# A change to a kernel

A Trainium2 kernel in raw Bass. Each change is traced through the code before it is run; then its result is given, and at the end why.

## The inputs

The reference program's inputs, by name, type and shape:

~~~text
x: float32 [2, 1024, 256]
ctx_768: float32 [2, 64, 192]
L0_xattn_Wq: float32 [256, 256]
L0_xattn_bq: float32 [256]
L0_xattn_Wk: float32 [192, 256]
L0_xattn_bk: float32 [256]
L0_xattn_Wv: float32 [192, 256]
L0_xattn_bv: float32 [256]
L0_xattn_W1: float32 [256, 512]
L0_xattn_b1: float32 [512]
L0_xattn_W2: float32 [512, 256]
L0_xattn_b2: float32 [256]
L0_ffn_wi: float32 [1024, 256]
L0_ffn_bi: float32 [1024]
L0_ffn_wo: float32 [256, 1024]
L0_ffn_bo: float32 [256]
L0_ffn_lora_A: float32 [8, 16, 256]
L0_ffn_lora_B: float32 [8, 1024, 16]
L0_ffn_gate_w: float32 [8, 256]
L0_ffn_gate_b: float32 [8]
L1_xattn_Wq: float32 [256, 256]
L1_xattn_bq: float32 [256]
L1_xattn_Wk: float32 [192, 256]
L1_xattn_bk: float32 [256]
L1_xattn_Wv: float32 [192, 256]
L1_xattn_bv: float32 [256]
L1_ffn_weight: float32 [256, 256]
L1_ffn_disha: float32 [64, 256]
~~~

## The kernel

This version passes the check below. Parts that the changes do not touch are left out, as marked.

~~~python
import numpy as np
import concourse.bass as bass
import concourse.mybir as mybir
F32 = mybir.dt.float32
F32R = mybir.dt.float32r
U32 = mybir.dt.uint32
ALU = mybir.AluOpType
ACT = mybir.ActivationFunctionType
AX = mybir.AxisListType
P = 128
BATCH, SEQ, D = 2, 1024, 256
KEYS, DC = 64, 192
# ... lines 13 to 15 left out
DFF, EXPERTS, RANK = 1024, 8, 16
T = 256
NT = T // P
NBLK = BATCH * SEQ // T
BPB = SEQ // T
KC = D // P
# ... lines 22 to 25 left out
NF1 = F1 // P
NFF = DFF // P
GA = EXPERTS * RANK + EXPERTS
# ... lines 29 to 32 left out
NDF = NFF // 2
NDH = NF1 // 2
# ... lines 35 to 37 left out
WIDTHS = {"wq": KC * D, "ga": KC * GA, "w1": KC * F1, "w2": NF1 * D, "lb": DFF, "wi": KC * DFF, "wo": NFF * D}
CHUNKS = {"wq": KC, "ga": KC, "w1": KC, "w2": NF1, "lb": 1, "wi": KC, "wo": NFF}
HIGH_ORDER = ["wq", "w1", "w2", "wi", "ga", "lb", "wo"]
GW = 2 * KEYS + D
SY = KEYS + D
SCORE, LINEAR = (0, D), (KEYS, 0)
FIRST = [("ident", P), ("cols", 20), ("kmask", 8), ("pmask", 2)]
# ... lines 45 to 48 left out
def build(nc, io):
    sb = lambda name, shape, dt=F32: nc.alloc_sbuf_tensor(name, [shape[0], int(np.prod(shape[1:]))], dt)
# ... lines 51 to 55 left out
    def r3(t, a, lo=0, hi=None, rows=P):
        v = t[0:rows, lo:hi] if hi is not None else t[0:rows, lo:]
        return v.rearrange("p (a n) -> p a n", a=a)
    def pair(name, a, width):
        return tuple(r3(sb(f"{name}_{hl}", [P, width], F32R), a) for hl in "hl")
    def here():
        return -(-nc.sbuf_base // 32) * 32
    def over(name, shape, dt, offset):
        return nc.alloc_sbuf_tensor_at(name, [shape[0], int(np.prod(shape[1:]))], dt, offset=offset)
# ... lines 65 to 69 left out
    HH, HL, R1 = r3(hid_h, NFF), r3(hid_l, NFF), r3(r1, NFF)
    XTC = pair("xtc", KC, KC * T)
    AT = pair("at", 2, 2 * T)
    ET = pair("et", 1, P)
    ET_END = pair("et_end", 1, P)
    x2, x3, x4 = (sb(n, [P, NT * D]) for n in ("x2", "x3", "x4"))
    X2, X3, X4 = (r3(t, NT) for t in (x2, x3, x4))
    room_end = nc.sbuf_base
    XTF = pair("xtf", KC, KC * T)
    am = sb("am", [P, 3 * T])
    xn2 = sb("xn2", [P, NT * D])
    wh, wl, raw = {}, {}, {}
    for n, width in WIDTHS.items():
        wh[n] = sb(n + "_h", [P, width], F32R)
        at = here()
# ... lines 85 to 88 left out
    def views(t, parts):
        out, at = {}, 0
# ... lines 91 to 95 left out
    kept = sb("kept", [P, sum(n for _, n in KEPT)])
    ident, cols, kmask, pmask = (views(first, FIRST)[n] for n, _ in FIRST)
    ones_pair, b2row, gbrow, eid = (views(kept, KEPT)[n] for n, _ in KEPT)
# ... lines 99 to 113 stand in the diff
    v1 = sb("v1", [P, BATCH * D])
    v1t = sb("v1t", [P, BATCH * D])
    late = sb("late", [P, 2 * D])
    avg = sb("avg", [P, 1])
    y = sb("y", [P, NT * D])
    Y = r3(y, NT)
    gb = sb("gb", [P, BATCH * KEYS])
    xin, xr, xmid, xg, xn1 = (sb(n, [P, NT * D]) for n in ("xin", "xr", "xmid", "xg", "xn1"))
    XIN, XMID, XG = r3(xin, NT), r3(xmid, NT), r3(xg, NT)
    XN = {j: r3(t, NT) for j, t in ((1, xn1), (2, xn2))}
    XTA = pair("xta", KC, KC * T)
    QU = pair("qu", KC, KC * T)
    OA = pair("oa", KC, KC * T)
# ... lines 127 to 130 left out
    HS, HS32 = (r3(hs_h, NF1), r3(hs_l, NF1)), r3(hs32, NF1)
# ... lines 132 to 139 left out
    lnst = {j: (sb(f"st{j}", [P, NT * 6]), sb(f"mv{j}", [P, NT * 2]), sb(f"ve{j}", [P, NT]), sb(f"nm{j}", [P, NT]),
# ... lines 141 to 146 left out
    SC1 = r3(sc1, NT)
    mx1, sum1, rec1 = (sb(n, [P, NT]) for n in ("mx1", "sum1", "rec1"))
# ... lines 149 to 167 left out
    psT, psI, psS, psP = (nc.alloc_psum_tensor(n, [P, 1024], F32) for n in ("psT", "psI", "psS", "psP"))
    T_, I_, S_, P_ = (lambda k, t=t: t[:, 512 * k:512 * k + 512] for t in (psT, psI, psS, psP))
    BANKS = (I_(0), I_(1), S_(0), S_(1))
    TURN, SCORES, ETS = (T_(0), S_(0)), (T_(1), S_(1)), (ET, ET_END)
    as32 = lambda ap: ap.bitcast(F32)
    x_v = io["x"].rearrange("(b p t) d -> b p t d", p=P, t=NT)
    out_v = io["out"].rearrange("(b p t) d -> b p t d", p=P, t=NT)
    S = sem
    block = nc.Block()
    with block:
        @block.sync
        def _(sp):
# ... lines 180 to 232 left out
        def _(pe):
            mm = nc.tensor.matmul
            def three(out, lhs, rhs, chunks, passes=range(3), start=True, stop=True, **kw):
                n = len(chunks)
                for q in passes:
                    a, b = ((0, 0), (1, 0), (0, 1))[q]
                    for k, c in enumerate(chunks):
# ... lines 240 to 245 stand in the diff
                return lambda a, c: halves[a][:, c, lo:lo + n]
            def transposes(j, b, bank):
                for t in range(NT):
                    pe.wait_ge(S(f"ln{j}_xh"), b * NT + t + 1)
                    for c in range(KC):
                        last = nc.tensor.transpose(bank[:, c * T + t * P:c * T + (t + 1) * P],
                                                   XN[j][:, t, c * P:(c + 1) * P], ident)
                last.then_inc(S(f"ln{j}_T"), 1)
            def split_in(j, b):
                pe.wait_ge(S(f"ln{j}_l"), b + 1)
# ... lines 256 to 267 stand in the diff
                    if b % BPB == 0:
                        pe.wait_ge(S(f"kb{b // BPB}"), 1)
                    if b > 0:
                        pe.wait_ge(S("hs"), b * NDH)
# ... lines 272 to 283 left out
            def a_scores(b, d):
# ... lines 285 to 297 left out
            def a_attend(b, m):
# ... lines 299 to 301 left out
                at = b // BPB * D
                for d in (2 * m, 2 * m + 1):
                    pe.wait_ge(S("ex"), b * DPAIRS + d + 1)
                    for c in (2 * d, 2 * d + 1):
                        rows = slice(PW * (c % GPC), PW * (c % GPC) + PW)
                        mm(P_(m)[rows, 0:T], v0[:, at + c * PW:at + (c + 1) * PW], EX[:, c, :], start=True, stop=True)
                        last = mm(P_(m)[rows, T:2 * T], ones_pair, EX[:, c, :], start=True, stop=True)
                last.then_inc(S("pv"), 1)
            def a_hidden(b, u):
# ... lines 311 to 340 stand in the diff
                    if b == 0:
                        pe.wait_ge(S("lo_wp"), 2)
                        pe.wait_ge(S("lo_w"), 3)
                    else:
                        pe.wait_ge(S("x2"), b * NT)
                if bank is None:
                    bank = I_(u % 2)
# ... lines 348 to 352 left out
            def f_lora(b, u, which, signal, bank=None):
                bank = I_(u % 2) if bank is None else bank
# ... lines 355 to 360 left out
            def f_first(b, u, bank=None):
                if u == 0:
                    if b == 0:
                        pe.wait_ge(S("lo_w"), 5)
                    pe.wait_ge(S("atl"), b + 1)
                f_lora(b, u, 0, "first_ps", bank)
# ... lines 367 to 380 stand in the diff
                    pe.wait_ge(S("z"), b * NT)
                for t in range(NT):
# ... lines 383 to 386 left out
            def folded_weights(b):
                return lambda a, c: GWS[a][:, c, b // BPB * KEYS:b // BPB * KEYS + SY]
            def c_scores(b, t):
                if t == 0:
# ... lines 391 to 398 stand in the diff
                pe.wait_ge(S("ex1"), b + 1)
                nc.tensor.transpose(T_(1)[:, 0:P], sc1[:, :], ident).then_inc(S("ex1T"), 1)
            def c_attend(b):
                if b == 0:
                    pe.wait_ge(S("vv_l"), 2)
                pe.wait_ge(S("el"), b + 1)
                at = b // BPB * 2
# ... lines 406 to 410 left out
            def fold_turn():
                pe.wait_ge(S("g_in"), BATCH)
                pe.wait_ge(S("v1"), 1)
                for b in range(BATCH):
                    for c in range(KC):
                        last = nc.tensor.transpose(T_(0)[:, (b * KC + c) * P:(b * KC + c + 1) * P],
                                                   v1[:, b * D + c * P:b * D + (c + 1) * P], ident)
                last.then_inc(S("v1t_ps"), 1)
# ... lines 419 to 425 stand in the diff
                last.then_inc(S("gw_mean"), 1)
            def fold_values():
                pe.wait_ge(S("v1t"), 1)
                pe.wait_ge(S("gw"), 1)
                for b in range(BATCH):
                    for c in range(KC):
                        last = mm(T_(0)[:, b * D:(b + 1) * D], v1t[:, (b * KC + c) * P:(b * KC + c + 1) * P],
                                  GWR[:, c, KEYS:KEYS + D], start=c == 0, stop=c == KC - 1)
                last.then_inc(S("vw_ps"), 1)
# ... lines 435 to 476 left out
            def last_f_out(b):
                for a, c, signal in ((0, 0, "hidh"), (0, 1, None), (1, 0, "hidl")):
                    for t in range(NT):
                        for f in range(NFF):
                            if signal and t == 0 and f % 2 == 0:
                                pe.wait_ge(S(signal), b * NDF + f // 2 + 1)
                            last = mm(P_(t)[:, 0:D], (HH, HL)[a][:, f, t * P:(t + 1) * P],
                                      (WH, WL)[c]["wo"][:, f, :], start=a == 0 and c == 0 and f == 0,
# ... lines 485 to 504 stand in the diff
                for t in range(NT):
                    pe.wait_ge(S("x2"), b * NT + t + 1)
# ... lines 507 to 515 left out
                at = b // BPB * 2
                for t in range(NT):
                    pe.wait_ge(S("el"), b + t + 1)
                    for q, (x, y_) in enumerate(((0, 0), (1, 0), (0, 1))):
                        last = mm(P_(t), ETS[t][x][0:KEYS, 0, :], VV[y_][0:KEYS, at:at + 2, :], start=q == 0, stop=q == 2)
# ... lines 521 to 550 stand in the diff
                if C_:
                    c_attend(c)
# ... lines 553 to 575 stand in the diff
                    a_row_scores(h, 0)
                if A_:
                    a_out(a)
                if F_:
                    f_out(f, 0)
# ... lines 581 to 587 stand in the diff
                    values1()
                if A_:
                    transposes(2, a, T_(1))
# ... lines 591 to 597 stand in the diff
                    f_gate(a, h)
# ... lines 599 to 604 stand in the diff
                        c_turn(f)
                    f_base(a, 0)
# ... lines 607 to 623 stand in the diff
            end(NBLK - 1)
        @block.scalar
        def _(act):
            A = nc.scalar.activation
# ... lines 628 to 632 left out
            def high(j, b, dst, bank):
                act.wait_ge(S(f"ln{j}_T"), b + 1)
                A(dst[0], bank.rearrange("p (c n) -> p c n", c=KC), ACT.Identity).then_inc(S(f"ln{j}_h"), 1)
            def queries(b):
                act.wait_ge(S("q_ps"), b + 1)
                for m in range(KC):
                    A(QU[0][:, m, :], P_(0)[:, m * T:(m + 1) * T], ACT.Identity,
                      bias=cols[:, BQ + m:BQ + m + 1]).then_inc(S("qh"), 1)
# ... lines 641 to 644 left out
            def exps(b, d):
                act.wait_ge(S("sc"), b * DPAIRS + d + 1)
                A(EX[:, 2 * d:2 * d + 2, :], S_(d % 2).rearrange("p (k n) -> p k n", k=2), ACT.Exp,
                  scale=SCALE).then_inc(S("ex"), 1)
            def attended(b, m):
                act.wait_ge(S("o32"), b * KC + m + 1)
                A(OA[0][:, m, :], O32[:, m, :], ACT.Identity).then_inc(S("oh"), 1)
            def hidden(b, u):
                act.wait_ge(S("hs_ps"), b * NDH + u + 1)
                for k in range(2):
                    c = 2 * u + k
                    last = A(HS32[:, c, :], S_(u)[:, k * T:(k + 1) * T], ACT.Relu, bias=cols[:, B1 + c:B1 + c + 1])
                last.then_inc(S("hs"), 1)
            def hidden_high(b, u):
                act.wait_ge(S("hs"), b * NDH + u + 1)
                A(HS[0][:, 2 * u:2 * u + 2, :], HS32[:, 2 * u:2 * u + 2, :], ACT.Identity).then_inc(S("hsh"), 1)
            def sorted_exps(b):
                act.wait_ge(S("srtd"), b + 1)
# ... lines 663 to 669 stand in the diff
                for k in range(2):
                    f = 2 * u + k
                    last = A(R1[:, f, :], bank[:, k * T:(k + 1) * T], ACT.Relu, bias=cols[:, BI + f:BI + f + 1])
                last.then_inc(S("r1"), 1)
# ... lines 674 to 676 left out
            def weights_exp(b):
                act.wait_ge(S("mx1"), b + 1)
                for t in range(NT):
                    last = A(SC1[:, t, :], SC1[:, t, :], ACT.Exp, bias=mx1[:, t:t + 1])
                last.then_inc(S("ex1"), 1)
            def linear(b):
                if b > 0:
                    act.wait_ge(S("x4"), b)
                for t in range(NT):
                    act.wait_ge(S("sc1_ps"), b * NT + t + 1)
                    at = LINEAR[b // BPB]
                    A(Y[:, t, :], T_(t)[:, at:at + D], ACT.Identity).then_inc(S("y"), 1)
            def weights_high(b):
                act.wait_ge(S("ex1T"), b + 1)
                A(ET[0][:, 0, :], T_(1)[:, 0:P], ACT.Identity).then_inc(S("eh"), 1)
            def store(b):
                act.wait_ge(S("x4"), b + 1)
                act.dma_start(out_v[b], X4).then_inc(S("stored"), 16)
            def load(n):
                act.dma_start(raw[n][:, :], io[n]).then_inc(S("ld_" + n), 16)
            def high_weights(n):
                act.wait_ge(S("ld_" + n), 16)
# ... lines 699 to 706 stand in the diff
                first_relu(f, 2, BANKS[2])
                first_relu(f, 3, BANKS[3])
                for u in range(NDF):
# ... lines 710 to 715 left out
            def end(b):
# ... lines 717 to 719 left out
                at = LINEAR[b // BPB]
                for t in range(NT):
                    act.wait_ge(S("mx1"), b + t + 1)
                    A(SC1[:, t, :], SC1[:, t, :], ACT.Exp, bias=mx1[:, t:t + 1]).then_inc(S("ex1"), 1)
                    A(Y[:, t, :], SCORES[t][:, at:at + D], ACT.Identity).then_inc(S("y"), 1)
                    act.wait_ge(S("ex1T"), b + t + 1)
                    A(ETS[t][0][0:KEYS, 0, :], TURN[t][0:KEYS, 0:P], ACT.Identity).then_inc(S("eh"), 1)
                act.wait_ge(S("x4"), b + 1)
# ... lines 728 to 748 stand in the diff
                    weights_high(c)
                if F_:
# ... lines 751 to 753 left out
                if a == 0:
                    high_weights("w2")
                if H_:
# ... lines 757 to 788 stand in the diff
                    high_weights("wo")
                if F_:
# ... lines 791 to 834 left out
        def _(dve):
# ... lines 836 to 844 stand in the diff
                    V.bn_aggr(mean_var[:, t, :], r3(st, NT)[:, t, :]).then_inc(S(f"ln{j}_mv"), 1)
                dve.wait_ge(S(f"ln{j}_mv"), (b + 1) * NT)
                if j < 3:
                    V.tensor_scalar(nm[:, :], mean_var[:, :, 0], -1.0, None, MULT).then_inc(S(f"ln{j}_ve"), 1)
                V.tensor_scalar(ve[:, :], mean_var[:, :, 1], EPS, None, ADD).then_inc(S(f"ln{j}_ve"), 1)
            def low(j, b, dst, bank):
                dve.wait_ge(S(f"ln{j}_h"), b + 1)
                V.tensor_tensor(dst[1], bank.rearrange("p (c n) -> p c n", c=KC), as32(dst[0]), SUB).then_inc(
                    S(f"ln{j}_l"), 1)
# ... lines 854 to 862 left out
            def attended(b, m):
                dve.wait_ge(S("pv"), b * KC + m + 1)
                V.reciprocal(REC[:, m, :], P_(m)[:, T:2 * T]).then_inc(S("rec"), 1)
                dve.wait_ge(S("rec"), b * KC + m + 1)
                V.tensor_tensor(O32[:, m, :], P_(m)[:, 0:T], REC[:, m, :], MULT).then_inc(S("o32"), 1)
# ... lines 868 to 897 left out
                V.tensor_tensor(am[:, T:2 * T], am[:, 2 * T:3 * T], am[:, 0:T], SUB).then_inc(S("am"), 1)
            def gates(b):
# ... lines 900 to 902 left out
                V.tensor_tensor(gnum[:, :], e3[:, :, 0], e3[:, :, 1], ADD).then_inc(S("gsum"), 1)
                dve.wait_ge(S("gsum"), (b + 1) * 2)
                V.reciprocal(grec[:, :], gsum[:, :]).then_inc(S("grec"), 1)
                dve.wait_ge(S("grec"), b + 1)
# ... lines 907 to 913 stand in the diff
                for k in range(2):
                    f = 2 * u + k
                    last = V.scalar_tensor_tensor(out=R1[:, f, :], in0=bank[:, k * T:(k + 1) * T],
                                                  scalar=nbi[:, f:f + 1], in1=R1[:, f, :], op0=MAX, op1=ADD)
                last.then_inc(S("hid"), 1)
            def second_residual(b, bank=I_(0)):
                dve.wait_ge(S("x2_ps"), b + 1)
                dve.wait_ge(S("xg"), b + 1)
                for t in range(NT):
                    V.scalar_tensor_tensor(out=X2[:, t, :], in0=bank[:, t * D:(t + 1) * D], scalar=gate[:, t:t + 1],
                                           in1=XG[:, t, :], op0=MULT, op1=ADD).then_inc(S("x2"), 1)
            def weights_shift(b):
                dve.wait_ge(S("ln3_rs"), b + 1)
                at = SCORE[b // BPB]
                for t in range(NT):
                    dve.wait_ge(S("sc1_ps"), b * NT + t + 1)
                    V.scalar_tensor_tensor(out=SC1[:, t, :], in0=T_(t)[:, at:at + KEYS], scalar=lnst[3][4][:, t:t + 1],
                                           in1=gb[:, b // BPB * KEYS:(b // BPB + 1) * KEYS], op0=MULT,
                                           op1=ADD).then_inc(S("sc1b"), 1)
                dve.wait_ge(S("sc1b"), (b + 1) * NT)
                V.reduce_max(mx1[:, :], SC1, AX.X, negate=True).then_inc(S("mx1"), 1)
            def weights_sums(b):
                dve.wait_ge(S("ex1"), b + 1)
                V.reduce_sum(sum1[:, :], SC1, AX.X).then_inc(S("sum1"), 1)
# ... lines 938 to 942 left out
            def third_residual(b):
                dve.wait_ge(S("p1"), b + 1)
                dve.wait_ge(S("rec1"), b + 1)
                for t in range(NT):
                    V.scalar_tensor_tensor(out=X3[:, t, :], in0=T_(t)[:, 0:D], scalar=rec1[:, t:t + 1],
                                           in1=X2[:, t, :], op0=MULT, op1=ADD).then_inc(S("x3"), 1)
            def scaled_linear(b):
                dve.wait_ge(S("y"), (b + 1) * NT)
                for t in range(NT):
                    V.scalar_tensor_tensor(out=Y[:, t, :], in0=T_(t)[:, D:2 * D], scalar=rec1[:, t:t + 1],
                                           in1=Y[:, t, :], op0=MULT, op1=ADD).then_inc(S("z"), 1)
            def fourth_residual(b):
                dve.wait_ge(S("ln4_rs"), b + 1)
                dve.wait_ge(S("z"), (b + 1) * NT)
                if b > 0:
                    dve.wait_ge(S("stored"), b * 16)
                for t in range(NT):
                    last = V.scalar_tensor_tensor(out=X4[:, t, :], in0=Y[:, t, :], scalar=lnst[4][4][:, t:t + 1],
                                                  in1=X3[:, t, :], op0=MULT, op1=ADD)
                last.then_inc(S("x4"), 1)
            def drain(f, c):
                lora_low(f)
# ... lines 965 to 973 stand in the diff
                fourth_residual(c)
            def tile_stats(j, b, t, src):
                st, mv, ve = lnst[j][:3]
                V.bn_stats(r3(st, NT)[:, t, :], src[:, t, :]).then_inc(S(f"ln{j}_st"), 1)
# ... lines 978 to 981 left out
            def tile_low(j, b, t, dst):
                dve.wait_ge(S(f"ln{j}_h"), b + t + 1)
                part = slice(t * P, (t + 1) * P)
                V.tensor_tensor(dst[1][:, :, part], TURN[t][:, 0:KC * P].rearrange("p (c n) -> p c n", c=KC),
                                as32(dst[0][:, :, part]), SUB).then_inc(S(f"ln{j}_l"), 1)
            def end(b):
# ... lines 988 to 991 left out
                def statistics(t):
                    dve.wait_ge(S("x2"), b * NT + t + 1)
                    tile_stats(3, b, t, X2)
# ... lines 995 to 1001 left out
                at = SCORE[b // BPB]
# ... lines 1003 to 1018 left out
                for t in range(NT):
                    dve.wait_ge(S("p1"), b + t + 1)
                    dve.wait_ge(S("rec1"), b + t + 1)
                    V.scalar_tensor_tensor(out=X3[:, t, :], in0=P_(t)[:, 0:D], scalar=rec1[:, t:t + 1],
                                           in1=X2[:, t, :], op0=MULT, op1=ADD).then_inc(S("x3"), 1)
                    dve.wait_ge(S("x3"), b * NT + t + 1)
                    tile_stats(4, b, t, X3)
                    dve.wait_ge(S("y"), b * NT + t + 1)
                    V.scalar_tensor_tensor(out=Y[:, t, :], in0=P_(t)[:, D:2 * D], scalar=rec1[:, t:t + 1],
                                           in1=Y[:, t, :], op0=MULT, op1=ADD).then_inc(S("z"), 1)
                dve.wait_ge(S("stored"), b * 16)
                for t in range(NT):
                    dve.wait_ge(S("ln4_rs"), b + t + 1)
                    dve.wait_ge(S("z"), b * NT + t + 1)
                    V.scalar_tensor_tensor(out=X4[:, t, :], in0=Y[:, t, :], scalar=lnst[4][4][:, t:t + 1],
                                           in1=X3[:, t, :], op0=MULT, op1=ADD).then_inc(S("x4"), 1)
            def body(a, f, c, h):
                A_, F_, C_, H_ = (v is not None for v in (a, f, c, h))
                if F_:
                    lora_low(f)
# ... lines 1039 to 1044 left out
                if H_:
                    dve.wait_ge(S("x_in"), (h + 1) * 16)
# ... lines 1047 to 1089 stand in the diff
                    queries_low(h)
                if H_:
# ... lines 1092 to 1102 left out
                    constant()
                if A_:
# ... lines 1105 to 1121 stand in the diff
                V.tensor_tensor(wl[n][:, at], raw[n][:, at], as32(wh[n][:, at]), SUB).then_inc(S("lo_w"), 1)
            def diagonal(kd, kt, signal):
# ... lines 1124 to 1129 left out
            def first_values(b, bank):
                dve.wait_ge(S("v0_ps"), BATCH)
                at = slice(b * D, (b + 1) * D)
# ... lines 1133 to 1135 left out
            def constant():
# ... lines 1137 to 1141 left out
                V.tensor_tensor(r3(kt1, KC), I_(0)[:, 0:KC * P].rearrange("p (m n) -> p m n", m=KC),
                                cols[:, BK1:BK1 + KC].unsqueeze(2).broadcast_to([P, KC, P]), ADD).then_inc(S("kt1"), 1)
                dve.wait_ge(S("ld_passing"), 16)
                dve.wait_ge(S("v1_ps"), 1)
# ... lines 1146 to 1151 stand in the diff
            low_weights("wq")
            dve.wait_ge(S("kt0_h"), KC)
# ... lines 1154 to 1179 left out
        def _(pool):
            G_ = nc.gpsimd
            def scale(j, b):
                _, _, ve, nm, rs, nmr = lnst[j]
# ... lines 1184 to 1220 left out
            def end(b):
                for j in (3, 4):
                    _, _, ve, _, rs, _ = lnst[j]
# ... lines 1224 to 1227 left out
            def body(a, f, c, h):
                A_, F_, C_, H_ = (v is not None for v in (a, f, c, h))
# ... lines 1230 to 1262 left out
            def low_weights(n, k, parts):
                pool.wait_ge(S("hi_w"), HIGH_ORDER.index(n) + 1)
                at = slice(k * WIDTHS[n] // parts, (k + 1) * WIDTHS[n] // parts)
                G_.tensor_tensor(wl[n][:, at], raw[n][:, at], as32(wh[n][:, at]), ALU.subtract).then_inc(S("lo_wp"), 1)
# ... lines 1267 to 1344 left out
~~~

## The check

Each version is built for the chip and then run in the instruction-level simulator with its race detector on. The run must end, and the outputs must be finite and agree with the reference within bounds. A version can fail by a data race, a semaphore race, a deadlock, NaN or inf, wrong values, a read of memory that it has not written, or a refusal by the build. The simulator fills memory that was never written with NaN and refuses most reads of bytes that still belong to an earlier tile.

## Change 1, to the kernel above

~~~diff
--- before.py
+++ after.py
@@ -99,15 +99,15 @@
     nbi = sb("nbi", [P, NFF])
     crow = sb("crow", [P, D])
     mhalf = sb("mhalf", [P, NT])
+    zeros = sb("zeros", [P, T])
     ks = sb("ks", [SROWS, BATCH * KV_S], F32R)
     KS = r3(ks, BATCH * PAIRS, rows=SROWS)
     kb = sb("kb", [P, BATCH * KV_B], F32R)
     KB = r3(kb, BATCH * KC)
     v0 = sb("v0", [P, BATCH * D])
     gw_h = sb("gw_h", [P, KC * GW], F32R)
-    gw_at = here()
     gw_l = sb("gw_l", [P, KC * GW], F32R)
-    gw = over("gw", [P, KC * GW], F32, gw_at)
+    gw = sb("gw", [P, KC * GW])
     GWR, GWS = r3(gw, KC), (r3(gw_h, KC), r3(gw_l, KC))
     vv_h, vv_l = sb("vv_h", [P, BATCH * 2 * D], F32R), sb("vv_l", [P, BATCH * 2 * D], F32R)
     VV = (r3(vv_h, 2 * BATCH), r3(vv_l, 2 * BATCH))
@@ -240,6 +240,13 @@
                         last = mm(out, lhs(a, c), rhs(b, c), start=start and q == 0 and k == 0,
                                   stop=stop and q == 2 and k == n - 1, **kw)
                 return last
+            def passes(parts, chunks, pairs, start, stop):
+                for a, b in pairs:
+                    for i, (out, lhs, rhs) in enumerate(parts):
+                        for k, c in enumerate(chunks):
+                            last = mm(out, lhs(a, c), rhs(b, c), start=start and (a, b) == pairs[0] and i == 0 and k == 0,
+                                      stop=stop and k == len(chunks) - 1, skip_group_check=True)
+                return last
             def w(name, m, n=P):
                 return lambda a, c: (WH, WL)[a][name][:, c, m:m + n]
             def x_of(halves, lo=0, n=T):
@@ -256,12 +263,13 @@
             def a_queries(b):
                 if b == 0:
                     pe.wait_ge(S("lo_w"), 1)
-                split_in(1, b)
-                if b > 0:
+                else:
                     pe.wait_ge(S("o32"), (b - 1) * KC + 1)
-                for m in range(KC):
-                    last = three(P_(0)[:, m * T:(m + 1) * T], w("wq", m * P), x_of(XTA), range(KC))
-                last.then_inc(S("q_ps"), 1)
+                parts = [(P_(0)[:, m * T:(m + 1) * T], w("wq", m * P), x_of(XTA)) for m in range(KC)]
+                pe.wait_ge(S("ln1_h"), b + 1)
+                passes(parts, range(KC), ((0, 0), (1, 0)), True, False)
+                pe.wait_ge(S("ln1_l"), b + 1)
+                passes(parts, range(KC), ((0, 1),), False, True).then_inc(S("q_ps"), 1)
             def a_row_scores(b, t, bank=S_):
                 if t == 0:
                     pe.wait_ge(S("qh"), (b + 1) * KC)
@@ -311,30 +319,34 @@
                 if u == 0:
                     if b == 0:
                         pe.wait_ge(S("lo_w"), 2)
+                    pe.wait_ge(S("oh"), (b + 1) * KC)
+                parts = [(S_(u)[:, k * T:(k + 1) * T], w("w1", (2 * u + k) * P), x_of(OA)) for k in range(2)]
+                passes(parts, range(KC), ((0, 0), (1, 0)), True, False)
+                if u == 0:
                     pe.wait_ge(S("ol"), (b + 1) * KC)
-                for k in range(2):
-                    last = three(S_(u)[:, k * T:(k + 1) * T], w("w1", (2 * u + k) * P), x_of(OA), range(KC))
-                last.then_inc(S("hs_ps"), 1)
+                passes(parts, range(KC), ((0, 1),), False, True).then_inc(S("hs_ps"), 1)
             def a_out(b):
                 if b == 0:
                     pe.wait_ge(S("lo_wp"), 1)
+                parts = [(P_(1)[:, t * D:(t + 1) * D], x_of(HS, t * P, P), w("w2", 0, D)) for t in range(NT)]
+                pe.wait_ge(S("hsh"), (b + 1) * NDH)
+                passes(parts, range(NF1), ((0, 0), (0, 1)), True, False)
                 pe.wait_ge(S("hsl"), (b + 1) * NDH)
-                for t in range(NT):
-                    last = three(P_(1)[:, t * D:(t + 1) * D], x_of(HS, t * P, P), w("w2", 0, D), range(NF1))
-                last.then_inc(S("x1_ps"), 1)
+                passes(parts, range(NF1), ((1, 0),), False, True).then_inc(S("x1_ps"), 1)
             def f_gate(b, h):
                 if b == 0:
                     pe.wait_ge(S("lo_w"), 4)
-                split_in(2, b)
                 if h is not None:
                     pe.wait_ge(S("ql"), (h + 1) * KC)
-                for t in range(NT):
-                    last = three(P_(0)[:, t * 256:t * 256 + GA], x_of(XTF, t * P, P), w("ga", 0, GA), range(KC))
-                last.then_inc(S("ga_ps"), 1)
+                parts = [(P_(0)[:, t * 256:t * 256 + GA], x_of(XTF, t * P, P), w("ga", 0, GA)) for t in range(NT)]
+                pe.wait_ge(S("ln2_h"), b + 1)
+                passes(parts, range(KC), ((0, 0), (0, 1)), True, False)
+                pe.wait_ge(S("ln2_l"), b + 1)
+                passes(parts, range(KC), ((1, 0),), False, True).then_inc(S("ga_ps"), 1)
             def f_lora_transposes(b):
                 pe.wait_ge(S("am"), b + 1)
                 for k in range(2 * NT):
-                    last = nc.tensor.transpose(T_(1)[:, k * P:(k + 1) * P], am[:, k * P:(k + 1) * P], ident)
+                    last = nc.tensor.transpose(P_(0)[:, k * P:(k + 1) * P], am[:, k * P:(k + 1) * P], ident)
                 last.then_inc(S("amT"), 1)
             def f_base(b, u, bank=None):
                 if u == 0:
@@ -367,14 +379,19 @@
             def f_second(b, u, bank=None):
                 pe.wait_ge(S("r1"), b * NDF + u + 1)
                 f_lora(b, u, 1, "second_ps", bank)
-            def f_out(b, t, passes=range(3)):
+            def f_out(b, t, high=True, low=True):
                 if t == 0:
                     if b == 0:
                         pe.wait_ge(S("lo_wp"), 4)
+                    pe.wait_ge(S("hidh"), (b + 1) * NDF)
+                part = [(I_(0)[:, t * D:(t + 1) * D], x_of((HH, HL), t * P, P), w("wo", 0, D))]
+                if high:
+                    passes(part, range(NFF), ((0, 0), (0, 1)), t == 0, False)
+                if low:
                     pe.wait_ge(S("hidl"), (b + 1) * NDF)
-                last = three(I_(0)[:, t * D:(t + 1) * D], x_of((HH, HL), t * P, P), w("wo", 0, D), range(NFF), passes)
-                if t == NT - 1 and 2 in passes:
-                    last.then_inc(S("x2_ps"), 1)
+                    last = passes(part, range(NFF), ((1, 0),), False, True)
+                    if t == NT - 1:
+                        last.then_inc(S("x2_ps"), 1)
             def c_turn(b):
                 pe.wait_ge(S("x2"), (b + 1) * NT)
                 if b > 0:
@@ -391,8 +408,6 @@
                     if b == 0:
                         pe.wait_ge(S("gw_l"), 1)
                     split_in(3, b)
-                else:
-                    pe.wait_ge(S("atl"), b + 2)
                 three(T_(t)[:, 0:SY], x_of(XTC, t * P, P), folded_weights(b), range(KC)).then_inc(S("sc1_ps"), 1)
             def c_transpose(b):
                 pe.wait_ge(S("y"), (b + 1) * NT)
@@ -419,7 +434,6 @@
             def fold_means():
                 pe.wait_ge(S("avg"), 1)
                 pe.wait_ge(S("wc_sum"), 1)
-                pe.wait_ge(S("atl"), 1)
                 for c in range(KC):
                     last = mm(T_(1)[:, 0:GW], avg[:, 0:1].broadcast_to([P, P]), GWR[:, c, :], start=c == 0,
                               stop=c == KC - 1)
@@ -485,20 +499,23 @@
                                       stop=a == 1 and f == NFF - 1, skip_group_check=True)
                         if a == 1:
                             last.then_inc(S("x2_ps"), 1)
+            def filler(bank, count):
+                for _ in range(count):
+                    mm(bank[:, 0:T], zeros[:, 0:P], zeros[:, :], start=True, stop=True)
             def drain(f, c):
                 f_lora_transposes(f)
                 c_scores(c, 0)
+                c_scores(c, 1)
                 f_base(f, 2, BANKS[2])
-                c_scores(c, 1)
-                f_base(f, 3, BANKS[3])
                 f_first(f, 0, BANKS[0])
                 f_first(f, 1, BANKS[1])
                 c_transpose(c)
+                f_base(f, 3, BANKS[3])
                 f_first(f, 2, BANKS[2])
                 f_first(f, 3, BANKS[3])
+                c_attend(c)
                 for u in range(NDF):
                     f_second(f, u, BANKS[u])
-                c_attend(c)
                 last_f_out(f)
             def end(b):
                 pe.wait_ge(S("z"), b * NT)
@@ -521,30 +538,32 @@
                     last.then_inc(S("p1"), 1)
             def body(a, f, c, h):
                 A_, F_, C_, H_ = (v is not None for v in (a, f, c, h))
-                if F_:
-                    f_lora_transposes(f)
                 if A_:
                     a_scores(a, 0)
                     a_scores(a, 1)
+                if F_:
+                    f_lora_transposes(f)
                 if C_:
                     c_scores(c, 0)
                     c_scores(c, 1)
                 if F_:
                     f_first(f, 0)
                     f_first(f, 1)
+                if A_:
+                    a_scores(a, 2)
+                if a == 0:
+                    filler(I_(0), 2)
+                if A_:
+                    a_attend(a, 0)
                 if F_:
                     f_second(f, 0)
                 if f == 0:
-                    fold_turn()
                     fold_means()
-                if A_:
-                    a_scores(a, 2)
                 if C_:
                     c_transpose(c)
                 if F_:
                     f_second(f, 1)
                 if A_:
-                    a_attend(a, 0)
                     a_scores(a, 3)
                 if F_:
                     f_base(f, 2)
@@ -553,23 +572,28 @@
                 if A_:
                     a_attend(a, 1)
                 if F_:
-                    if f == 0:
-                        fold_values()
                     f_first(f, 2)
                     f_base(f, 3)
                     f_second(f, 2)
                     f_first(f, 3)
-                if H_:
+                if a == 0:
+                    filler(I_(0), 3)
+                    transposes(1, h, T_(1))
+                    filler(I_(0), 5)
+                if A_:
+                    a_hidden(a, 0)
+                if H_ and a > 0:
                     if f == 0:
                         pe.wait_ge(S("gw"), 1)
                     if C_:
                         pe.wait_ge(S("z"), (c + 1) * NT)
                     transposes(1, h, T_(1))
                 if A_:
-                    a_hidden(a, 0)
                     a_hidden(a, 1)
                 if H_:
                     a_queries(h)
+                if f == 0:
+                    fold_values()
                 if F_:
                     f_second(f, 3)
                 if H_:
@@ -581,7 +605,7 @@
                 if H_:
                     a_row_scores(h, 1)
                 if F_:
-                    f_out(f, 1, (0,))
+                    f_out(f, 1, low=False)
                 if a == 0:
                     constant_row()
                     keys1()
@@ -591,7 +615,7 @@
                 if a == 0:
                     folded_keys()
                 if F_:
-                    f_out(f, 1, (1, 2))
+                    f_out(f, 1, high=False)
                 if H_:
                     a_max_transposes(h)
                 if A_:
@@ -599,6 +623,7 @@
                     if a == 0:
                         pe.wait_ge(S("v1"), 1)
                         pe.wait_ge(S("gb"), 1)
+                        fold_turn()
                     if F_:
                         if f == 0:
                             pe.wait_ge(S("vv_l"), 2)
@@ -607,17 +632,24 @@
                     f_base(a, 1)
                 elif F_:
                     c_turn(f)
+            pe.wait_ge(S("zeros"), 1)
+            filler(P_(1), 4)
             keys0()
+            filler(P_(1), 3)
             pe.wait_ge(S("ld_first"), 16)
             transposes(1, 0, T_(1))
+            filler(P_(1), 2)
             a_queries(0)
+            filler(P_(1), 2)
             a_row_scores(0, 0)
             pe.wait_ge(S("kt0_l"), KC)
             a_row_scores(0, 1, I_)
             pe.wait_ge(S("ld_kv0"), 16)
             for b in range(BATCH):
                 values(T_(0)[:, b * D:(b + 1) * D], kv0, b).then_inc(S("v0_ps"), 1)
+            filler(P_(1), 2)
             a_max_transposes(0)
+            filler(I_(0), 8)
             for i in range(NBLK):
                 body(i, i - 1 if i >= 1 else None, i - 2 if i >= 2 else None, i + 1 if i + 1 < NBLK else None)
             drain(NBLK - 1, NBLK - 2)
@@ -663,7 +695,7 @@
                 A(srte[:, :], srtd[:, :], ACT.Exp).then_inc(S("srte"), 1)
             def lora_high(b):
                 act.wait_ge(S("amT"), b + 1)
-                A(AT[0], T_(1).rearrange("p (c n) -> p c n", c=2), ACT.Identity).then_inc(S("ath"), 1)
+                A(AT[0], P_(0).rearrange("p (c n) -> p c n", c=2), ACT.Identity).then_inc(S("ath"), 1)
             def first_relu(b, u, bank=None):
                 bank = I_(u % 2) if bank is None else bank
                 act.wait_ge(S("first_ps"), b * NDF + u + 1)
@@ -699,8 +731,8 @@
                 A(wh[n][:, :], raw[n][:, :], ACT.Identity).then_inc(S("hi_w"), 1)
             def drain(f, c):
                 lora_high(f)
+                linear(c)
                 weights_exp(c)
-                linear(c)
                 first_relu(f, 0, BANKS[0])
                 first_relu(f, 1, BANKS[1])
                 weights_high(c)
@@ -728,21 +760,23 @@
                 act.dma_start(out_v[b][:, 0, :], X4[:, 0, :]).then_inc(S("stored"), 16)
             def body(a, f, c, h):
                 A_, F_, C_, H_ = (v is not None for v in (a, f, c, h))
+                if A_:
+                    exps(a, 0)
                 if F_:
                     lora_high(f)
                 if A_:
-                    exps(a, 0)
                     exps(a, 1)
-                if F_:
-                    first_relu(f, 0)
-                if C_:
-                    weights_exp(c)
-                    linear(c)
-                if F_:
-                    first_relu(f, 1)
                 if f == 0:
                     act.wait_ge(S("v1t_ps"), 1)
                     A(v1t[:, :], T_(0), ACT.Identity).then_inc(S("v1t"), 1)
+                    act.wait_ge(S("v1"), 1)
+                    A(VV[0][:, 0:2 * BATCH:2, :], r3(v1, BATCH), ACT.Identity).then_inc(S("vv_h"), 1)
+                if C_:
+                    linear(c)
+                    weights_exp(c)
+                if F_:
+                    first_relu(f, 0)
+                    first_relu(f, 1)
                 if A_:
                     exps(a, 2)
                 if C_:
@@ -757,32 +791,34 @@
                     normalise(1, h, XIN)
                 if F_:
                     sum_high(f, 1)
+                if A_:
+                    attended(a, 0)
+                if F_:
                     first_relu(f, 2)
+                if A_:
+                    attended(a, 1)
+                if F_:
+                    first_relu(f, 3)
                 if f == 0:
-                    act.wait_ge(S("v1"), 1)
-                    A(VV[0][:, 0:2 * BATCH:2, :], r3(v1, BATCH), ACT.Identity).then_inc(S("vv_h"), 1)
                     act.wait_ge(S("gw"), 1)
                     A(gw_h[:, :], gw[:, :], ACT.Identity).then_inc(S("gw_h"), 1)
-                if A_:
-                    attended(a, 0)
-                    attended(a, 1)
+                if a == 0:
+                    high(1, h, XTA, T_(1))
+                    high_weights("wi")
+                if H_ and a > 0:
+                    high(1, h, XTA, T_(1))
+                if A_:
+                    hidden(a, 0)
+                    hidden_high(a, 0)
+                    hidden(a, 1)
+                if H_:
+                    queries(h)
+                if A_:
+                    hidden_high(a, 1)
                 if f == 0:
                     act.wait_ge(S("vw_ps"), 1)
                     A(VV[0][:, 1:2 * BATCH:2, :], T_(0).rearrange("p (b n) -> p b n", b=BATCH), ACT.Identity).then_inc(
                         S("vv_h"), 1)
-                if F_:
-                    first_relu(f, 3)
-                if H_:
-                    high(1, h, XTA, T_(1))
-                if a == 0:
-                    high_weights("wi")
-                if A_:
-                    hidden(a, 0)
-                    hidden_high(a, 0)
-                    hidden(a, 1)
-                    hidden_high(a, 1)
-                if H_:
-                    queries(h)
                 if a == 0:
                     high_weights("ga")
                     high_weights("lb")
@@ -836,9 +872,13 @@
             V = nc.vector
             SUB, ADD, MULT, MAX = ALU.subtract, ALU.add, ALU.mult, ALU.max
             def norm_stats(j, b, src):
+                statistics(j, b, src)
+                moments(j, b)
+            def statistics(j, b, src):
+                for t in range(NT):
+                    V.bn_stats(r3(lnst[j][0], NT)[:, t, :], src[:, t, :]).then_inc(S(f"ln{j}_st"), 1)
+            def moments(j, b):
                 st, mv, ve, nm = lnst[j][:4]
-                for t in range(NT):
-                    V.bn_stats(r3(st, NT)[:, t, :], src[:, t, :]).then_inc(S(f"ln{j}_st"), 1)
                 mean_var = r3(mv, NT)
                 dve.wait_ge(S(f"ln{j}_st"), (b + 1) * NT)
                 for t in range(NT):
@@ -907,7 +947,7 @@
                 V.tensor_tensor(gate[:, :], gnum[:, :], grec[:, :], MULT).then_inc(S("gate"), 1)
             def lora_low(b):
                 dve.wait_ge(S("ath"), b + 1)
-                V.tensor_tensor(AT[1], T_(1).rearrange("p (c n) -> p c n", c=2), as32(AT[0]), SUB).then_inc(S("atl"), 1)
+                V.tensor_tensor(AT[1], P_(0).rearrange("p (c n) -> p c n", c=2), as32(AT[0]), SUB).then_inc(S("atl"), 1)
             def hidden_sum(b, u, bank=None):
                 bank = I_(u % 2) if bank is None else bank
                 dve.wait_ge(S("second_ps"), b * NDF + u + 1)
@@ -965,9 +1005,9 @@
                 weights_shift(c)
                 weights_sums(c)
                 weights_low(c)
+                third_residual(c)
                 for u in range(NDF):
                     hidden_sum(f, u, BANKS[u])
-                third_residual(c)
                 scaled_linear(c)
                 dve.wait_ge(S("x3"), (c + 1) * NT)
                 norm_stats(4, c, X3)
@@ -1047,43 +1087,37 @@
                     norm_stats(1, h, XIN)
                 if C_:
                     weights_sums(c)
+                if F_:
+                    hidden_sum(f, 0)
+                    hidden_sum(f, 1)
+                if C_:
                     weights_low(c)
-                if F_:
-                    hidden_sum(f, 0)
+                if A_:
+                    attended(a, 0)
+                    attended(a, 1)
+                if C_:
+                    third_residual(c)
+                    scaled_linear(c)
                 if f == 0:
                     dve.wait_ge(S("gw_mean"), 1)
                     V.tensor_tensor(GWR, GWR, T_(1)[:, 0:GW].unsqueeze(1).broadcast_to([P, KC, GW]), SUB).then_inc(
                         S("gw"), 1)
                 if F_:
-                    hidden_sum(f, 1)
-                if A_:
-                    attended(a, 0)
-                if C_:
-                    third_residual(c)
+                    hidden_sum(f, 2)
                 if f == 0:
                     dve.wait_ge(S("vv_h"), 1)
                     V.tensor_tensor(VV[1][:, 0:2 * BATCH:2, :], r3(v1, BATCH), as32(VV[0][:, 0:2 * BATCH:2, :]),
                                     SUB).then_inc(S("vv_l"), 1)
-                if A_:
-                    attended(a, 1)
-                if C_:
-                    scaled_linear(c)
-                if f == 0:
-                    dve.wait_ge(S("gw_h"), 1)
-                    dve.wait_ge(S("vw_ps"), 1)
-                    V.tensor_tensor(gw_l[:, :], gw[:, :], as32(gw_h[:, :]), SUB).then_inc(S("gw_l"), 1)
-                    dve.wait_ge(S("vv_h"), 2)
-                    V.tensor_tensor(VV[1][:, 1:2 * BATCH:2, :], T_(0).rearrange("p (b n) -> p b n", b=BATCH),
-                                    as32(VV[0][:, 1:2 * BATCH:2, :]), SUB).then_inc(S("vv_l"), 1)
-                if H_:
-                    low(1, h, XTA, T_(1))
-                if a == 0:
-                    low_weights("wi", 1, 2)
-                if F_:
-                    hidden_sum(f, 2)
                 if C_:
                     dve.wait_ge(S("x3"), (c + 1) * NT)
                     norm_stats(4, c, X3)
+                if H_:
+                    low(1, h, XTA, T_(1))
+                if f == 0:
+                    dve.wait_ge(S("gw_h"), 1)
+                    V.tensor_tensor(gw_l[:, :], gw[:, :], as32(gw_h[:, :]), SUB).then_inc(S("gw_l"), 1)
+                if a == 0:
+                    low_weights("wi", 1, 2)
                 if F_:
                     hidden_sum(f, 3)
                 if H_:
@@ -1105,17 +1139,21 @@
                     low(2, a, XTF, T_(1))
                 if a == 0:
                     low_weights("lb")
+                if f == 0:
+                    dve.wait_ge(S("vv_h"), 2)
+                    V.tensor_tensor(VV[1][:, 1:2 * BATCH:2, :], T_(0).rearrange("p (b n) -> p b n", b=BATCH),
+                                    as32(VV[0][:, 1:2 * BATCH:2, :]), SUB).then_inc(S("vv_l"), 1)
                 if F_:
                     second_residual(f)
+                    dve.wait_ge(S("x2"), (f + 1) * NT)
+                    statistics(3, f, X2)
                 if A_:
                     experts(a)
                 if F_:
                     low(3, f, XTC, T_(0))
+                    moments(3, f)
                 if A_:
                     gates(a)
-                if F_:
-                    dve.wait_ge(S("x2"), (f + 1) * NT)
-                    norm_stats(3, f, X2)
             def low_weights(n, k=0, parts=1):
                 dve.wait_ge(S("hi_w"), HIGH_ORDER.index(n) + 1)
                 at = slice(k * WIDTHS[n] // parts, (k + 1) * WIDTHS[n] // parts)
@@ -1146,6 +1184,7 @@
                 V.tensor_tensor(r3(v1, BATCH), I_(1).rearrange("p (b n) -> p b n", b=BATCH),
                                 bvrow1.unsqueeze(1).broadcast_to([P, BATCH, D]), ADD).then_inc(S("v1"), 1)
             V.memset(avg[:, :], 1.0 / D).then_inc(S("avg"), 1)
+            V.memset(zeros[:, :], 0.0).then_inc(S("zeros"), 1)
             V.memset(mhalf[:, :], -0.5).then_inc(S("mhalf"), 1)
             dve.wait_ge(S("x_in"), 16)
             norm_stats(1, 0, XIN)
~~~

### Trace

1. The hunks, in order:
   - Allocation: new `zeros` [P,256] F32. `gw` stops overlaying `gw_l` and gets its own 2·384·4 = 3072 bytes.
   - PE helper `passes`: one `start` per call, several outputs in one bank.
   - `a_queries`, `a_hidden`, `a_out`, `f_gate` (P_(0), S_(u), P_(1), P_(0)): reordered products, with the high-half wait before the low-half wait.
   - `f_lora_transposes`, `lora_high`, `lora_low`: T_(1) becomes P_(0).
   - `f_out`: flags `high` and `low`, in I_(0).
   - `c_scores`, `fold_means`: an `atl` wait goes.
   - `filler` writes P_(1) or I_(0).
   - PE, ACT and DVE `body` and `drain` are reordered. `fold_turn` moves to block 0 and `fold_values` moves later.
   - ACT: `linear` comes before `weights_exp`.
   - DVE: `norm_stats` is split, and `zeros` gets a memset.

2. Space and names. Growth is 1024 + 3072 = 4096 bytes per partition. The total cannot be formed, since many allocations are left out. `zeros` is written by `V.memset(zeros[:, :], 0.0).then_inc(S("zeros"), 1)`, and PE executes `pe.wait_ge(S("zeros"), 1)` before its first filler, so no unwritten byte is read. DVE reaches that memset before any wait on PE work shown there. The operands are F32 [128,128] and [128,256], and the output is 256 fp32 columns in one bank, which is legal. Inside `three`, the parameter `passes` shadows the new function only locally.

3. Does `passes` accumulate correctly with two outputs in a bank? For `a_queries`, the first matmul (i=0, k=0, pair (0,0)) has start; P_(0) columns 256–511 get start False. The Trainium skill's PSUM page says a first-flag matmul clears the bits of the whole 2 KiB bank over the quadrants written, and later matmuls overwrite where the bit is clear. With 128 output partitions all four quadrants clear, so m=1 overwrites and then adds. The second call has start False and adds. The same holds for S_(u), P_(1), and P_(0) at offsets 0 and 256 with 136 columns.

4. Are the three products still the right ones? `a_queries`: weight is lhs, pairs (0,0),(1,0) use only `XTA[0]` after `ln1_h`; (0,1) follows `ln1_l`. `f_gate`: x is lhs, (0,0),(0,1) after `ln2_h`, (1,0) after `ln2_l`. `a_out`: (0,0),(0,1) after `hsh`, (1,0) after `hsl`. `a_hidden`: `oh`, then `ol`. Each set is complete and each half is awaited.

5. `f_out`. t=0 starts at the first matmul and runs all pairs. t=1 with `low=False` runs (0,0),(0,1) with start False into columns 256–511, whose bits the t=0 start cleared. `high=False` later adds (1,0) and increments `x2_ps`. Between them the code printed for F_ puts no other matmul in I_(0); `keys1` and the fillers belong to a=0, where f is None. The wait `hidh ≥ (b+1)*NDF` follows all four `hidden_sum` reads if `sum_high` waits on `hid`; that line is left out.

6. LoRA transposes in P_(0). Before: `f_gate(f)` left logits there, and `pe.wait_ge(S("am"), b + 1)` comes after `am`, which is derived from them. `gates`, as printed, uses `e3` and SBUF operands. After: `a_attend(a,0)` writes P_(0), but `f_first(f,0)` earlier on PE waits `atl ≥ f+1`, so both readers have ended. Block 1: `am` 1, `atl` 1, then attend. In the drain, `last_f_out` follows the same wait.

7. Is T_(1) free without the `atl` waits? `c_scores(c,1)` overwrites what `high(2)` and `low(2)` read. The previous block's `f_gate` waited `ln2_l`, earlier on PE. `fold_means` in block 1 has the same cover (`ln2_l` 1). Then `transposes(1,2,T_(1))` waits `gw ≥ 1`, after DVE's read of the mean. This closes.

8. Folding. `fold_turn` now ends block 0, after `v1` and `gb`, and also waits `g_in ≥ 2`; its producer is left out. In block 1 ACT copies T_(0) to `v1t`; PE's next T_(0) write there is `fold_values`, which waits `v1t`. ACT then DVE read `vw_ps`, and `c_turn(0)` sits behind `vv_l ≥ 2`. `gw_l` may now be written before `fold_values` reads `gw`, and separate storage makes that harmless.

9. Fillers. P_(1) before block 0: no printed reader of P_(1) is pending; the bank of `keys0` is left out. `filler(I_(0),8)` follows `a_row_scores(0,1,I_)` and `a_max_transposes(0)`. Could the row maximum still be read? A transpose of the maxima needs them; its wait is left out. The block-0 fillers of 2, 3 and 5 come before `keys1`, on the same in-order PE.

10. Deadlock, block 2 (a=2, f=1, c=0, h=3). ACT: exps 0, `lora_high`, exps 1, `linear`, `weights_exp`, relus. PE gives scores 0 and 1, `amT`, `sc1_ps` 1 and 2, `first_ps`, scores 2. DVE `hidden_sum(1,1)` needs `f_second(f,1)`, which follows `c_transpose`, fed by `y` and `ex1`; both come from ACT before its relus. `weights_low` feeds `c_attend`, which precedes `a_attend(a,1)`, which feeds `attended(a,1)`; `third_residual` follows. `first_relu(f,2)` waits `first_ps`, after `a_attend(a,1)`. No cycle appears. Block 0: `transposes(1,1)` precede `a_hidden`, and ACT does `high` before `hidden`. Drain: `c_attend` precedes `f_second`, and DVE has `third_residual` before `hidden_sum`, which agrees.

11. `linear(c)` before `weights_exp(c)`. Formerly `mx1` ordered ACT's reads of T_(t) after DVE's `weights_shift`. Now both wait for `sc1_ps` (DVE also `ln3_rs`), so ACT and DVE may read one bank together. The Trainium skill's PSUM page counts read with read as a collision on silicon. The check, however, speaks of accesses that nothing orders, and two reads of disjoint columns change no byte. For the later write, `c_transpose` waits `y` and `ex1`, and `ex1` follows `mx1`, so both readers precede it. Y is guarded by `x4 ≥ c`. This remains a risk, not a proven failure in the simulator.

12. The split `norm_stats(3)`: `statistics` raises `ln3_st`, and `moments` waits (f+1)·2. `low(3)` between them needs `ln3_h`, which ACT's `high` raises after `c_turn`, and `c_turn` waits `x2`. The local `statistics(t)` in `end` stays local.

13. Weighing: accumulation, bank reuse and queue order close on printed lines. The riskiest new access is the P_(0) transpose for LoRA, closed by `am` before it and `atl` in `f_first` after it. Residual doubt lies in the shared T_ reads, the unseen space total and hidden banks under the fillers. The forecast is a pass.

Verdict before the run: it passes the check (chance of passing: 68 in 100).

### Result

The version failed with a data race.

~~~text
PsumBankConflict: PSUM bank conflict (core 0): DVE READ(psT) and the earlier Activation READ(psT) both use PSUM bank 0, partitions 0-31, and nothing orders them: the earlier instruction is Activation instruction #91 and engine DVE is only synchronized with Activation instructions through #89.
Prior Instruction I-3133 : ACT Activation wait:S[sc1_ps]>=1 out=[dt.float32@y_set:[[512, 128], [1, 256]]] in=[dt.float32@psT_set+64:[[1024, 128], [1, 256]], 0, 1, 0] func=ActivationFunctionType.Identity  update:S[y]++1
Current Instruction I-3852 : DVE TensorScalarPtr wait:S[sc1_ps]>=1 out=[dt.float32@sc1_set:[[128, 128], [1, 64]]] in=[dt.float32@psT_set:[[1024, 128], [1, 64]], dt.float32@rs3_set:[[2, 128], [1, 1]], dt.float32@gb_set:[[128, 128], [1, 64]]] op0=AluOpType.mult reverse0=False op1=AluOpType.add reverse1=False apply_transpose=False is_tensor_scalar_addr=False is_scalar_tensor_tensor=True is_tensor_tensor_scan=False negate_second_output=False  update:S[sc1b]++1
~~~

## Trying a fix

Step 11 already found this: `linear(c)` ahead of `weights_exp(c)` drops the `mx1` order. The message pairs Activation #91, I-3133, with DVE I-3852: both wait for `sc1_ps` >= 1 and read bank 0. `linear` has to wait for `sc1b`; that mends body and drain alike.

~~~diff
--- before.py
+++ after.py
@@ -717,4 +717,5 @@
                 for t in range(NT):
                     act.wait_ge(S("sc1_ps"), b * NT + t + 1)
+                    act.wait_ge(S("sc1b"), b * NT + t + 1)
                     at = LINEAR[b // BPB]
                     A(Y[:, t, :], T_(t)[:, at:at + D], ACT.Identity).then_inc(S("y"), 1)
~~~

Each DVE read of `T_(t)` raises `sc1b`, so the ACT read of that bank now follows it, in every block. `sc1b` comes before the `mx1` that ACT formerly awaited at this place, so no new cycle is expected, and `linear` stays ahead of `weights_exp`. No space is added. The remaining risk is a second conflict behind this one, likely in a hidden reader of the filler banks or the moved LoRA transposes. Chance of passing: 77 in 100.

The patched version passed the check.

The run bears out the cause: with `act.wait_ge(S("sc1b"), b * NT + t + 1)` the check passes, though the patched version was not run on a chip. The patch cures the fault and gives up the overlap of both reads of one tile. "Each DVE read of `T_(t)` raises `sc1b`" holds for `weights_shift` alone: `third_residual` raises `x3`. "In every block" is false: the last runs `end`. A DVE wait on `y` before each read in `weights_shift` would order the same pair the other way round; it was not run, and its freedom from deadlock rests partly on left-out lines of the DVE `body`.

## Why change 1 failed

The rule that decides comes from the message and the Trainium skill's PSUM page: two engines may not touch one bank and quadrant unordered, read against read included. Before the change the wait in `weights_exp`, ahead of `linear` in `body` and `drain`, put ACT's bank reads last. A chip would be harmed if the reads overlap: the page measures ScalarE-read with VectorE-read raising `PSUM_COLLISION` and returning wrong data.

The trace in hindsight. Step 11 reached the exact pair and then dismissed it: "two reads of disjoint columns change no byte". It assumed without checking that the checker compares bytes. The check as printed names a data race without saying what the detector compares, so the step's "speaks of accesses that nothing orders" is not in it and gave no exemption for reads; and the PSUM page, which the step itself cited for silicon, says reads collide by bank and quadrant, whichever columns they use. The step even stated what had ordered the two reads and no longer did. That was the finding, yet it was entered as a remaining risk.

Step 13 repeated the error by saying bank reuse closed and naming the P_(0) transposes as the riskiest access; the patched version keeps those transposes and passes. Step 8's "`fold_turn` now ends block 0" is loose: `f_base(a, 0)` still follows it on PE.

To carry over. When a reordering on one engine moves a PSUM read ahead of a wait, look for another engine that reads or writes the same bank and quadrant; two unordered reads can collide even on disjoint columns, so unless some other wait still orders the pair, the lost wait needs a replacement.
